# A change to a kernel

A Trainium2 kernel in raw Bass. Each change is traced through the code before it is run; then its result is given, and at the end why.

## The inputs

From the reference program:

~~~python
kernel_name = 'mk_lm_tower_d1_tok_ids512_r4_9efc51'
~~~

The reference program's inputs, by name, type and shape:

~~~text
x: int32 [32, 128]
itok_BS_0_21: int32 [32, 128]
L0_tok_W_embed: float32 [22, 128]
L0_tok_W_proj: float32 [128, 128]
L0_tok_b_proj: float32 [128]
L0_tok_W_gap: float32 [256]
L0_tok_b_gap: float32 [1]
L0_attn_Wq: float32 [8, 16]
L0_attn_Wk: float32 [8, 16]
L0_attn_Wv: float32 [8, 16, 16]
L0_attn_Wm: float32 [128, 128]
L0_ffn_Wg: float32 [128, 8]
L0_ffn_W: float32 [8, 128, 512]
L0_ffn_V: float32 [8, 128, 512]
L0_ffn_W2: float32 [8, 512, 128]
~~~

## The kernel

This version passes the check below. Parts that the changes do not touch are left out, as marked.

~~~python
import concourse.bass as bass
from concourse import mybir
from contextlib import ExitStack
def tower(nc, tok_x, tok_y, we_t, w_proj, b_proj, w_gap, b_gap, iota66, wqk_pl, wv_bd, w_m, w_g, w_up, v_up, w_down,
          eye, below, head_mask, row_consts, rank8, region0, out):
    f32 = mybir.dt.float32
    i32 = mybir.dt.int32
    ALU = mybir.AluOpType
    ACT = mybir.ActivationFunctionType
    AX = mybir.AxisListType
    NB, T, E = 32, 128, 128
    NV = we_t.shape[1]
    H = T // 2
# ... lines 14 to 21 stand in the diff
    ctx = ExitStack()
    with ctx:
        def sb(name, shape, dt=f32):
            return ctx.enter_context(nc.sbuf_tensor(name, shape, dt))
        def pb(name, shape, dt=f32):
            return ctx.enter_context(nc.psum_tensor(name, shape, dt))
        def sem(name):
# ... lines 29 to 35 stand in the diff
        NH, HD = 8, 16
        NQ = NB // 4
        TILES = 2 * NB * T // 128 + NX
        ROW = E + 2
        EPS = 1e-5
        xd_dram = nc.dram_tensor("xd_dram", (NX * REG + 128, ROW), f32).ap()
        y_dram = nc.dram_tensor("y_dram", (2 * NB * T, E), f32).ap()
        fr, bf16 = mybir.dt.float32r, mybir.dt.bfloat16
        V3 = 3 * NV
        wet_sb = sb("wet_sb", [E, NV])
        wproj_sb = sb("wproj_sb", [E, E])
        bproj_sb = sb("bproj_sb", [E, 1])
# ... lines 48 to 55 stand in the diff
        wqk_hi = sb("wqk_hi", [E, 4, 128], fr)
        wqk_lo = sb("wqk_lo", [E, 4, 128], fr)
        wm_hi = sb("wm_hi", [E, E], fr)
        wm_lo = sb("wm_lo", [E, E], fr)
        wg_sb = sb("wg_sb", [E, NX])
        eye_sb = sb("eye_sb", [128, 128])
# ... lines 62 to 67 left out
        run = sb("run", [128, NB + 1, NX])
        tokf = sb("tokf", [128, 2, NB])
        padt = sb("padt", [128, ROW])
        tili = sb("tili", [128, 4, TILES + 8], i32)
        tl = sb("tl", [128, 4, NX])
        ps = pb("ps", [128, 8, 512])
# ... lines 74 to 113 stand in the diff
        wdn = sb("wdn", [128, NX, FC, 2, E], fr)
        def parts_of(c):
            kind, e = c // NX, c % NX
            staged = stage[c % 2][:]
            if kind == 2:
                return wdn[:, e, :, 0, :], wdn[:, e, :, 1, :], staged.rearrange("p (c n) -> p c n", n=E)
            hi, lo = ((wup_hi, wup_lo), (vup_hi, vup_lo))[kind]
            return hi[:, e, :], lo[:, e, :], staged
# ... lines 122 to 128 left out
        on = [sb(f"on{k}", [T, 4, T]) for k in range(2)]
# ... lines 130 to 155 left out
        first = sb("first", [128, 4])
# ... lines 157 to 160 left out
        slot = sb("slot", [128, NQ, 2, 4], i32)
# ... lines 162 to 172 left out
        dest = sb("dest", [128, 4], i32)
# ... lines 174 to 183 left out
        s_cnt = sem("s_cnt")
        s_small = sem("s_small")
        s_smallv = sem("s_smallv")
        s_gyp = sem("s_gyp")
        s_gy = sem("s_gy")
        s_thp = sem("s_thp")
# ... lines 190 to 198 stand in the diff
        s_diff = sem("s_diff")
        s_coef = sem("s_coef")
        s_lnrow = sem("s_lnrow")
        s_ren = sem("s_ren")
# ... lines 203 to 210 stand in the diff
        s_tokx = sem("s_tokx")
        s_thw = [sem(f"s_thw{c}") for c in range(BLKS)]
        s_xntl = sem("s_xntl")
        s_ontl = sem("s_ontl")
# ... lines 215 to 283 left out
        block = ctx.enter_context(nc.Block())
        def need(eng, s, n):
            if n > 0:
                eng.wait_ge(s, n)
        def shifted(t, row, rows, second):
            a = t[:, row:row + rows, 0:H]
            return bass.AP(tensor=a.tensor, offset=a.offset, ap=[a.ap[0], [H + 1, rows], [1, second], [1, H]])
# ... lines 291 to 301 stand in the diff
                piece(n + ahead)
        def quad(piece, n, ahead):
            if (n + ahead) % 4 == 0 and 0 <= n + ahead < NB:
                piece((n + ahead) // 4)
        def pta(n):
            return n + (n + 1) // 2
        def ptd(n):
            return n // 2
        def at_tile(k):
            return slice(k, k + 1) if isinstance(k, int) else bass.ds(k, 1)
# ... lines 312 to 317 stand in the diff
            sp.dma_start(tokx[:], tok_x.partition_broadcast(V3)).then_inc(s_tokx, 16)
            sp.wait_ge(s_thf, NQ)
            sp.wait_ge(s_thr, NQ)
            for c in range(BLKS):
                lo, hi = c * ROWS, min((c + 1) * ROWS, T)
                sp.dma_start(th_dram[0][:, lo:hi, :].rearrange("b i j -> i b j"), thf[lo:hi, :, :]).then_inc(s_thw[c], 16)
                sp.dma_start(th_dram[1][:, T - hi:T - lo, :].rearrange("b i j -> i b j"),
                             thr[T - hi:T - lo, :, :]).then_inc(s_thw[c], 16)
                sp.wait_ge(s_thw[c], 32)
                sp.wait_ge(s_cnt, 2)
                for h in range(2):
# ... lines 329 to 349 stand in the diff
                need(sp, s_e2, q - 1)
                b = slice(4 * q, 4 * q + 4)
                sp.dma_start(h0q[q % 3][:], l_dram[0, b].rearrange("b i j -> i b j")).then_inc(s_ldq[q], 16)
                sp.dma_start(lbq[q % 2][:], l_dram[1, b].rearrange("b i j -> i b j")).then_inc(s_ldq[q], 16)
            def load_weights(c):
                kind, e = c // NX, c % NX
                need(sp, s_whi, c - 1)
                need(sp, s_wlo, c - 1)
# ... lines 358 to 369 left out
            for e in range(NX):
                row = sp.value_load(tili[0:1, 2, e:e + 1], min_val=0, max_val=NX * REG)
                sp.dma_start(xd_dram[bass.ds(row, 128), :], padt[:]).then_inc(s_padw, 16)
# ... lines 373 to 378 left out
            def load(k, c):
                row = sp.value_load(tili[0:1, 0, bass.ds(k, 1)] if not isinstance(k, int) else tili[0:1, 0, k:k + 1],
# ... lines 381 to 384 left out
                sp.dma_start(xrow[c], xd_dram[bass.ds(row, 128), :]).then_inc(s_xr[c], 16)
# ... lines 386 to 392 left out
            for q in range(NQ):
                b = slice(4 * q, 4 * q + 4)
# ... lines 395 to 397 left out
            for q in range(NQ):
                b = slice(4 * q, 4 * q + 4)
# ... lines 400 to 403 left out
        def _(pe):
            def three(dst, a, b, first=True, last=True):
                nc.tensor.matmul(dst, a[0], b[0], start=first, stop=False)
                nc.tensor.matmul(dst, a[0], b[1], start=False, stop=False)
                return nc.tensor.matmul(dst, a[1], b[0], start=False, stop=last)
            pe.wait_ge(s_in, 16 * 6)
            nc.tensor.matmul(ps[:, 0, 0:NV], wproj_sb[:], wet_sb[:], start=True, stop=True).then_inc(s_small, 1)
            pe.wait_ge(s_smallv, 1)
            nc.tensor.matmul(ps[0:NV, 1, 0:NV], zt[:], zt[:], start=True, stop=True)
            nc.tensor.matmul(ps[0:NV, 2, 0:2], zt[:], wgap_sb[:], start=True, stop=True).then_inc(s_small, 1)
            pe.wait_ge(s_smallv, 2)
            pe.wait_ge(s_ohy, 1)
            for q in range(NQ):
                nc.tensor.matmul(ps[0:V3, q, :], gpart[:, :, :].rearrange("p k v -> p (k v)"), ohy[:, 512 * q:512 * q + 512],
                                 start=True, stop=True).then_inc(s_gyp, 1)
            pe.wait_ge(s_oh, 1)
            for q in range(NQ):
                pe.wait_ge(s_gy, q + 1)
                for k in range(4):
                    b = 4 * q + k
                    m = nc.tensor.matmul(ps[:, q, T * k:T * k + T], ohx[:, b * T:b * T + T], gy[:, b * T:b * T + T],
                                         start=True, stop=True)
                m.then_inc(s_thp, 1)
            pe.wait_ge(s_cnt, 3)
            pe.wait_ge(s_thf, 1)
            pe.wait_ge(s_thr, 1)
            pe.wait_ge(s_const, 16 * 10)
            pe.wait_ge(s_thf, 2)
            pe.wait_ge(s_thr, 2)
            nc.tensor.matmul(ps[:, 1, 0:E], raw_v[:], raw_m[:], start=True, stop=True)
# ... lines 434 to 439 stand in the diff
                for k in range(4):
                    m = nc.tensor.transpose(ps[:, 0, T * k:T * k + T], xn[q % 2][:, k, :], eye_sb[:])
                m.then_inc(s_xntp, 1)
            def project(q):
# ... lines 444 to 446 left out
                need(pe, s_msk, q - 4)
                for k in range(4):
                    c = slice(T * k, T * k + T)
# ... lines 450 to 452 left out
            def distances(n):
                q, k = n // 4, n % 4
                g = slice(32 * k, 32 * k + 32)
                pe.wait_ge(s_qk, q + 1)
                need(pe, s_sq, n)
                need(pe, s_mn, n)
# ... lines 459 to 462 left out
            def turn_and_attend(n):
                turned = n - 1
                q, k = turned // 4, turned % 4
                if n < NB:
                    pe.wait_ge(s_p, n + 1)
                    need(pe, s_pta, pta(n))
                    need(pe, s_ptd, ptd(n))
                if n > 0:
                    need(pe, s_pta, pta(n))
                    need(pe, s_ptd, ptd(n))
                    pe.wait_ge(s_va, q + 1)
                    need(pe, s_on, turned)
                for h in range(NH):
                    if n < NB:
                        last = nc.tensor.transpose(ps[:, 5 + h // 4, T * (h % 4):T * (h % 4) + T],
                                                   sq[n % 3][:, T * h:T * h + T], eye_sb[:])
                        if h == NH - 1:
                            last.then_inc(s_ptp, 1)
# ... lines 481 to 486 left out
            def turn_heads(q):
# ... lines 488 to 490 left out
                need(pe, s_x3t, q - 1)
                for k in range(4):
                    m = nc.tensor.transpose(ps[:, 0, T * k:T * k + T], on[q % 2][:, k, :], eye_sb[:])
# ... lines 494 to 539 left out
            def column(k, c):
# ... lines 541 to 544 left out
                nc.tensor.transpose(ps[:, 0, 0:T], xrow[c][:, 0:E], eye_sb[:]).then_inc(s_xcp, 1)
# ... lines 546 to 554 left out
            def turn(k, c):
# ... lines 556 to 559 left out
                for n in range(FC):
                    m = nc.tensor.transpose(ps[:, 5 + 2 * (c % 2), T * n:T * n + T], hid[c % 2][:, T * n:T * n + T],
                                            eye_sb[:])
                m.then_inc(s_htp, 1)
            def down(k, c, e):
# ... lines 565 to 568 left out
                for n in range(FC):
                    b = slice(T * n, T * n + T)
                    low = [hidt_lo[c % 2][:, b], wdn[:, bass.ds(e, 1), n, 0, :].rearrange("p e n -> p (e n)")]
                    both = wdn[:, bass.ds(e, 1), n, :, :].rearrange("p e j n -> p (e j n)")
# ... lines 573 to 585 left out
            def pe_tiles(first, count):
                places = range(count)
                expert = {0: expert_of(first)}
                for n in places:
                    k, c = first + n, n % 4
# ... lines 591 to 608 left out
        def _(act):
            for dst, src in ((wet_sb[:], we_t), (wproj_sb[:], w_proj), (bproj_sb[:], b_proj),
                             (wgap_sb[:], w_gap), (bgap_sb[:], b_gap), (iota_sb[:], iota66)):
                act.dma_start(dst, src).then_inc(s_in, 16)
            for dst, src in ((raw_qk[:], wqk_pl.rearrange("g e c -> e g c")), (raw_v[:], wv_bd), (raw_m[:], w_m),
# ... lines 614 to 619 stand in the diff
            for q in range(8):
                act.wait_ge(s_thp, q + 1)
                nc.scalar.activation(thf[:, 4 * q:4 * q + 4, :],
                                     ps[:, q, :].rearrange("p (b j) -> p b j", j=T), ACT.Copy).then_inc(s_thf, 1)
            act.wait_ge(s_const, 16 * 10)
            nc.scalar.activation(wqk_hi[:], raw_qk[:], ACT.Copy)
            nc.scalar.activation(below_sb[:], raw_below[:], ACT.Copy)
# ... lines 627 to 663 stand in the diff
                act.wait_ge(s_lnv, k)
                nc.scalar.activation(r1[:, c, 0:n, :], lnv[:, c, 0:n, :], ACT.Exp, scale=-0.5).then_inc(s_root, 1)
            rounds = [0]
            def posterior(q):
                act.wait_ge(s_e2, q + 1)
                nc.scalar.activation(h0q[q % 3][:], h0q[q % 3][:], ACT.Exp).then_inc(s_h0, 1)
# ... lines 670 to 675 left out
            def tokens_high(q):
                act.wait_ge(s_xntp, q + 1)
                need(act, s_qkp, q - 1)
                nc.scalar.activation(xnt_hi[q % 2][:], ps[:, 0, :], ACT.Copy).then_inc(s_xnt, 1)
            def values(q):
                need(act, s_o, 4 * q - 4)
                act.wait_ge(s_xn, q + 1)
                nc.scalar.activation(va[q % 2][:, :, :, 0:HD], xn[q % 2][:].rearrange("p b (h d) -> p b h d", d=HD),
                                     ACT.Copy).then_inc(s_va, 1)
            def qk_high(q):
                act.wait_ge(s_qkp, q + 1)
                need(act, s_qk, q)
                nc.scalar.activation(qk_hi[:], ps[:, 2, 0:T], ACT.Copy).then_inc(s_qkh, 1)
            def square(n):
                act.wait_ge(s_mn, n + 1)
                need(act, s_ptp, n - 2)
                nc.scalar.activation(sq[n % 3][:], ps[:, 3:5, :].rearrange("p a n -> p (a n)"),
                                     ACT.Square).then_inc(s_sq, 1)
            def exponentials(n):
                act.wait_ge(s_sub, n + 1)
                nc.scalar.activation(sq[n % 3][:], sq[n % 3][:], ACT.Exp, scale=-1.0 / HD ** 0.5).then_inc(s_p, 1)
            def turned(n):
                act.wait_ge(s_ptp, n + 1)
                need(act, s_o, n - 1)
                nc.scalar.activation(pt[n % 2][:, 0:512], ps[:, 5, :], ACT.Copy).then_inc(s_pta, 1)
                if n % 2 == 0:
                    nc.scalar.activation(pt[n % 2][:, 512:1024], ps[:, 6, :], ACT.Copy).then_inc(s_pta, 1)
            def heads_high(q):
                act.wait_ge(s_ontp, q + 1)
                need(act, s_rp, q)
                nc.scalar.activation(ont_hi[:], ps[:, 0, :], ACT.Copy).then_inc(s_ont, 1)
            def copy_inputs(q):
                act.wait_ge(s_x3, q + 1)
                need(act, s_sent, q - 1)
                nc.scalar.activation(pay[q % 2][:, :, 1, 0:E], pay[q % 2][:, :, 0, 0:E], ACT.Copy).then_inc(s_x3c, 1)
            def inputs(q):
                act.wait_ge(s_x3tp, q + 1)
                need(act, s_lgp, q)
                nc.scalar.activation(x3t[:], ps[:, 0, :], ACT.Copy).then_inc(s_x3t, 1)
            def gates(q):
                act.wait_ge(s_df, q + 1)
                nc.scalar.activation(gate[:, 1, :], gate[:, 0, :], ACT.Exp).then_inc(s_ex, 1)
            def weights_high(c):
                hi, _, staged = parts_of(c)
                act.wait_ge(s_stage[c % 2], 16 * (c // 2 + 1))
                nc.scalar.activation(hi, staged, ACT.Copy).then_inc(s_whi, 1)
# ... lines 722 to 737 left out
            def columns(k, c):
# ... lines 739 to 741 left out
                nc.scalar.activation(xcol_hi[c % 2], ps[:, 0, 0:T], ACT.Copy).then_inc(s_xc, 1)
# ... lines 743 to 747 left out
            def hidden_high(k, c):
# ... lines 749 to 751 left out
                nc.scalar.activation(hidt_hi[c % 2][:], ps[:, 5 + 2 * (c % 2), :], ACT.Copy).then_inc(s_ht, 1)
            def gated_low(k, c):
# ... lines 754 to 757 left out
                nc.scalar.activation(ylow[c % 2], ps[:, 6, E:2 * E], ACT.Copy,
                                     scale=rowgate[:, c:c + 1]).then_inc(s_ylow, 1)
# ... lines 760 to 777 left out
        def _(pool):
            pool.memset(padt[:], 0.0).then_inc(s_pad0, 1)
            pool.wait_ge(s_pad0, 1)
            pool.memset(padt[:, E:E + 1], float(2 * NB * T)).then_inc(s_pad0, 1)
            pool.iota(tili[:, 3, 0:TILES], [[1, TILES]], base=0, channel_multiplier=0)
# ... lines 783 to 815 stand in the diff
                m = mn[:, n % 3, :]
                v = sq[n % 3][:].rearrange("p (h s) -> p h s", s=T)
                pool.wait_ge(s_sq, n + 1)
                pool.tensor_tensor(v, v, bass.AP(tensor=m.tensor, offset=m.offset, ap=[m.ap[0], [1, NH], [0, T]]),
                                   ALU.subtract).then_inc(s_sub, 1)
            def send(q, pairs):
# ... lines 822 to 824 left out
                for k in pairs:
                    for j in range(2):
                        pool.indirect_dma_start(xd_dram, bass.IndirectOffsetOnAxis(slot[:, q, j, k:k + 1], 0),
# ... lines 828 to 832 left out
            def sent(q):
# ... lines 834 to 837 left out
                pool.engine_nop().then_inc(s_sent, 1)
# ... lines 839 to 843 left out
            def scatter(k, c):
# ... lines 845 to 847 left out
                pool.indirect_dma_start(y_dram, bass.IndirectOffsetOnAxis(dest[:, c:c + 1], 0), yrow[c], None,
                                        bounds_check=2 * NB * T - 1, oob_is_err=False).then_inc(s_ys[c], 16)
# ... lines 850 to 853 left out
        def _(dve):
            chain = [0]
            def link(ins):
                chain[0] += 1
                ins.then_inc(s_dv, 1)
                dve.wait_ge(s_dv, chain[0])
            V_ = nc.vector
            dve.wait_ge(s_small, 1)
            V_.tensor_scalar(zt[:], ps[:, 0, 0:NV], bproj_sb[:, 0:1], None, ALU.add).then_inc(s_smallv, 1)
            dve.wait_ge(s_in, 16 * 6)
            dve.wait_ge(s_tok, 16)
            V_.tensor_scalar(ohy[:], toky[:], iota_sb[0:NV, 0:1], None, ALU.is_equal).then_inc(s_ohy, 1)
            dve.wait_ge(s_small, 2)
            V_.tensor_copy(uv[:], ps[0:NV, 2, 0:2])
            link(V_.tensor_copy(gm[:], ps[0:NV, 1, 0:NV]))
            link(V_.tensor_copy(gpart[:, 0, :], gm[:]))
            link(V_.tensor_tensor(gleft[:, 0, :], gm[:], gpart[:, 0, :], ALU.subtract))
            link(V_.tensor_copy(gpart[:, 1, :], gleft[:, 0, :]))
            link(V_.tensor_tensor(gleft[:, 1, :], gleft[:, 0, :], gpart[:, 1, :], ALU.subtract))
# ... lines 873 to 876 left out
            V_.reduce_sum(cnt[:, 1, 0, :], ohy[:, :].rearrange("p (b i) -> p b i", i=T), AX.X).then_inc(s_cnt, 1)
            for q in range(8):
                dve.wait_ge(s_thf, q + 1)
                V_.tensor_copy(thr[:, 4 * q:4 * q + 4, :],
                               ps[:, q, :].rearrange("p (b j) -> p b j", j=T)[:, :, ::-1]).then_inc(s_thr, 1)
            dve.wait_ge(s_oh, 1)
            V_.reduce_sum(cnt[:, 0, 0, :], ohx[0:NV, :].rearrange("p (b i) -> p b i", i=T), AX.X).then_inc(s_cnt, 1)
            dve.wait_ge(s_cnt, 2)
# ... lines 885 to 892 stand in the diff
            dve.wait_ge(s_consts, 2)
# ... lines 894 to 988 stand in the diff
                dve.wait_ge(s_ldq[q], 32)
                link(V_.tensor_tensor(h[:], h[:], thf[:, b, :], ALU.subtract))
                for k in range(4):
                    m = V_.scalar_tensor_tensor(h[:, k, :], h[:, k, :], nvt[:, 4 * q + k:4 * q + k + 1],
                                                lbq[q % 2][:, k, ::-1], ALU.add, ALU.add)
                m.then_inc(s_e2, 1)
            def moments(c, src):
# ... lines 996 to 1001 left out
                m = V_.tensor_scalar(var[:, c, 0, :], mv[:, c, :, 1], EPS, None, ALU.add)
                if c == 0:
                    link(m)
                    m = V_.scalar_tensor_tensor(var[:, 0, 1, :], var[:, 0, 0, :], EPS, mv[:, 0, :, 1], ALU.mult, ALU.add)
                m.then_inc(s_var, 1)
            rounds = [0]
            def inverse_roots(c, n):
# ... lines 1009 to 1011 left out
                link(V_.tensor_tensor(t, r, r, ALU.mult))
                link(V_.tensor_tensor(t, t, y, ALU.mult))
                link(V_.tensor_scalar(t, t, -0.5, 1.5, ALU.mult, ALU.add))
                link(V_.tensor_tensor(r, r, t, ALU.mult))
# ... lines 1016 to 1018 left out
            def first_norms(q):
                h = h0q[q % 3]
                inverse_roots(0, 2)
                for k in range(4):
                    m = V_.tensor_scalar(x1[q % 2][:, k, :], h[:, k, :], mv[:, 0, k, 0:1], r1[:, 0, 0, k:k + 1],
                                         ALU.subtract, ALU.mult)
                link(m)
                need(dve, s_va, q - 1)
                need(dve, s_xntp, q - 1)
                for k in range(4):
                    m = V_.tensor_scalar(xn[q % 2][:, k, :], h[:, k, :], mv[:, 0, k, 0:1], r1[:, 0, 1, k:k + 1],
                                         ALU.subtract, ALU.mult)
                m.then_inc(s_xn, 1)
                V_.tensor_tensor(h1[:, 4 * q:4 * q + 4, :], h[:], x1[q % 2][:], ALU.add).then_inc(s_hx, 1)
            def tokens_low(q):
                dve.wait_ge(s_xnt, q + 1)
                need(dve, s_qkp, q - 1)
                V_.tensor_tensor(xnt_lo[q % 2][:], ps[:, 0, :], xnt_hi[q % 2][:].bitcast(f32),
                                 ALU.subtract).then_inc(s_xntl, 1)
            def queries_keys(q):
                dve.wait_ge(s_qkh, q + 1)
                need(dve, s_d, 4 * q - 4)
# ... lines 1041 to 1044 left out
                V_.tensor_tensor(kx[q % 2][:].rearrange("p (h s) -> p h s", s=T), each(qk_k[:], NH),
                                 over(mask_sb[:], T), ALU.mult).then_inc(s_qk, 1)
            def nearest(n):
# ... lines 1048 to 1051 left out
                V_.tensor_tensor(mn[:, n % 3, :], rc[:, 0, :], rc[:, 0, :], ALU.mult).then_inc(s_mn, 1)
# ... lines 1053 to 1057 left out
            def normalise(n):
# ... lines 1059 to 1063 left out
                V_.tensor_tensor(on[q % 2][:, k, :].rearrange("p (h d) -> p h d", d=HD), o[:, :, 0:HD],
                                 over(rc[:, 1, :], HD), ALU.mult).then_inc(s_on, 1)
            def heads_low(q):
                dve.wait_ge(s_ont, q + 1)
                need(dve, s_rp, q)
                V_.tensor_tensor(ont_lo[:], ps[:, 0, :], ont_hi[:].bitcast(f32), ALU.subtract).then_inc(s_ontl, 1)
            def residual(q):
                dve.wait_ge(s_rp, q + 1)
                b = slice(4 * q, 4 * q + 4)
                V_.tensor_tensor(h1[:, b, :], h1[:, b, :], ps[:, 1, :].rearrange("p (b j) -> p b j", j=T),
                                 ALU.add).then_inc(s_h1, 1)
# ... lines 1075 to 1089 left out
            def choose(q):
# ... lines 1091 to 1095 left out
                V_.tensor_tensor(msk[:], ohk[:, 0], ohk[:, 1], ALU.add).then_inc(s_msk, 1)
                V_.tensor_tensor(gate[:, 0, :], top[:, 1, :], top[:, 0, :], ALU.subtract).then_inc(s_df, 1)
# ... lines 1098 to 1119 left out
            def weights_low(c):
                hi, lo, staged = parts_of(c)
                dve.wait_ge(s_whi, c + 1)
                V_.tensor_tensor(lo, staged, hi.bitcast(f32), ALU.subtract).then_inc(s_wlo, 1)
# ... lines 1124 to 1142 left out
            V_.tensor_copy(tili[:, 2, 0:NX], run[:, NB, :]).then_inc(s_counts, 1)
# ... lines 1144 to 1158 left out
            def hidden(k, c):
# ... lines 1160 to 1163 left out
                V_.tensor_tensor(hid[c % 2], act_up[c % 2], ps[:, 3 + c % 2, :], ALU.mult).then_inc(s_hid, 1)
# ... lines 1165 to 1170 left out
            def column_low(k, c):
# ... lines 1172 to 1174 left out
                V_.tensor_tensor(xcol_lo[c % 2], ps[:, 0, 0:T], xcol_hi[c % 2].bitcast(f32),
                                 ALU.subtract).then_inc(s_xcl, 1)
            def hidden_low(k, c):
# ... lines 1178 to 1180 left out
                V_.tensor_tensor(hidt_lo[c % 2][:], ps[:, 5 + 2 * (c % 2), :], hidt_hi[c % 2][:].bitcast(f32),
                                 ALU.subtract).then_inc(s_htl, 1)
            def gated(k, c):
# ... lines 1184 to 1186 left out
                V_.scalar_tensor_tensor(yrow[c], ps[:, 6, 0:E], rowgate[:, c:c + 1], ylow[c % 2], ALU.mult,
                                        ALU.add).then_inc(s_y, 1)
# ... lines 1189 to 1207 left out
            for q in range(NQ):
                b = slice(4 * q, 4 * q + 4)
                dve.wait_ge(s_yl[q], 32)
                V_.tensor_tensor(h1[:, b, :], h1[:, b, :], ya[q], ALU.add).then_inc(s_fin, 1)
                dve.wait_ge(s_fin, 2 * q + 1)
                V_.tensor_tensor(h1[:, b, :], h1[:, b, :], yb[q], ALU.add).then_inc(s_fin, 1)
# ... lines 1214 to 1265 left out
~~~

## The check

Each version is built for the chip and then run in the instruction-level simulator with its race detector on. The run must end, and the outputs must be finite and agree with the reference within bounds. A version can fail by a data race, a semaphore race, a deadlock, NaN or inf, wrong values, a read of memory that it has not written, or a refusal by the build. The simulator fills memory that was never written with NaN and refuses most reads of bytes that still belong to an earlier tile.

## Change 1, to the kernel above

~~~diff
--- before.py
+++ after.py
@@ -14,8 +14,11 @@
     ROWS = 26
     BLKS = 5
     STEPS = ROWS * BLKS
-    GR = 1
-    NG = ROWS // GR
+    SKEW = 2
+    LAG = 2
+    PART = 4
+    PARTS = -(-ROWS // PART)
+    RT = STEPS + 3
     NEG = -100000000.0
     X0 = 2.0 ** -60
     LNX0 = 60.0 * 0.6931471805599453
@@ -29,7 +32,6 @@
             return ctx.enter_context(nc.semaphore(name))
         th_dram = nc.dram_tensor("th_dram", (2, NB, T, T), f32).ap()
         l_dram = nc.dram_tensor("l_dram", (2, NB, T, T), f32).ap()
-        v_dram = nc.dram_tensor("v_dram", (NB,), f32).ap()
         REG = NB * T + 128
         NX, F = 8, 512
         FC = F // 128
@@ -48,8 +50,8 @@
         wgap_sb = sb("wgap_sb", [E, 2])
         bgap_sb = sb("bgap_sb", [128, 1])
         iota_sb = sb("iota_sb", [V3, 1])
-        gap = sb("gap", [128, 1])
-        vtot = sb("vtot", [128, NB])
+        n2a = sb("n2a", [128, 1])
+        offs = sb("offs", [128, 1])
         nvt = sb("nvt", [128, NB])
         thf = sb("thf", [T, NB, T])
         h1 = thf
@@ -74,40 +76,40 @@
         align = ExitStack()
         def al(name, shape, dt=f32):
             return align.enter_context(nc.sbuf_tensor(name, shape, dt))
-        M = al("M", [128, STEPS + 2, H + 1])
-        X = al("X", [128, STEPS + 2, H + 1])
+        MX = al("MX", [128, 2, RT, H + 1])
+        M, X = MX[:, 0], MX[:, 1]
+        TH = al("TH", [128, STEPS, H + 1])
         C = al("C", [128, 2, H])
-        N = al("N", [128, ROWS, H])
-        first_use = ExitStack()
-        toky = first_use.enter_context(nc.sbuf_tensor("toky", [NV, NB * T], i32))
-        first_use.close()
-        C3 = al("C3", [128, ROWS, 3, H])
         U = al("U", [128, 2, 2, H])
         V = al("V", [128, 2, H])
-        LNX = al("LNX", [128, ROWS, H + 1])
         lrow = al("lrow", [128, H + 1])
+        ledge = al("ledge", [128, 1])
         x0row = al("x0row", [128, H + 1])
         raw_qk = al("raw_qk", [E, 4, 128])
         raw_v = al("raw_v", [E, E])
         raw_m = al("raw_m", [E, E])
         raw_below = al("raw_below", [128, 128])
+        ones_f = al("ones_f", [128, 128])
         tokid = al("tokid", [128, 2, NB], i32)
+        bgap2 = al("bgap2", [128, 1])
         zt = al("zt", [E, NV])
         gm = al("gm", [NV, NV])
         gpart = al("gpart", [NV, 3, NV], bf16)
         gleft = al("gleft", [NV, 2, NV])
         uv = al("uv", [NV, 2])
         cnt = al("cnt", [NV, 2, 4, NB])
+        zdiag = al("zdiag", [128, NB])
+        thr = al("thr", [T, NB, T])
+        gy = al("gy", [V3, NB * T], bf16)
         onehot = ExitStack()
+        toky = onehot.enter_context(nc.sbuf_tensor("toky", [NV, NB * T], i32))
         tokx = onehot.enter_context(nc.sbuf_tensor("tokx", [V3, NB * T], i32))
         ohx = onehot.enter_context(nc.sbuf_tensor("ohx", [V3, NB * T], bf16))
         ohy = onehot.enter_context(nc.sbuf_tensor("ohy", [NV, NB * T], bf16))
-        gy = onehot.enter_context(nc.sbuf_tensor("gy", [V3, NB * T], bf16))
-        onehot.enter_context(nc.sbuf_tensor("gap_to_thr", [128, 2 * STEPS * H - NB * T - 5 * NB * T // 2], f32))
-        thr = onehot.enter_context(nc.sbuf_tensor("thr", [T, NB, T], f32))
         onehot.close()
-        TH = al("TH", [128, STEPS, H])
-        TAS = al("TAS", [128, STEPS, H])
+        N = al("N", [128, ROWS, H])
+        C3 = al("C3", [128, ROWS, 3, H])
+        LNX = al("LNX", [128, 3 * ROWS, H])
         align.close()
         wup_hi, wup_lo, vup_hi, vup_lo = (
             sb(n, [128, NX, F], fr) for n in ("wup_hi", "wup_lo", "vup_hi", "vup_lo"))
@@ -190,9 +192,8 @@
         s_thf = sem("s_thf")
         s_thr = sem("s_thr")
         s_th = [sem(f"s_th{c}") for c in range(BLKS)]
-        s_pad = sem("s_pad")
         s_gap = sem("s_gap")
-        s_tas = sem("s_tas")
+        s_edge = sem("s_edge")
         s_init = sem("s_init")
         s_gauge = sem("s_gauge")
         s_lin = sem("s_lin")
@@ -203,8 +204,9 @@
         s_lnx = sem("s_lnx")
         s_l = sem("s_l")
         s_lst = sem("s_lst")
-        s_vst = sem("s_vst")
-        s_v = sem("s_v")
+        s_lend = sem("s_lend")
+        s_zd = sem("s_zd")
+        s_zp = sem("s_zp")
         s_e2 = sem("s_e2")
         s_out = sem("s_out")
         s_ohy = sem("s_ohy")
@@ -291,11 +293,33 @@
         def cells(t, s, lo, hi):
             return t[:, s, lo:hi]
         def span(c, h):
-            lo, hi = max(c * ROWS, h), min((c + 1) * ROWS, T + h)
+            lo, hi = max(c * ROWS, SKEW * h), min((c + 1) * ROWS, T + SKEW * h)
             return lo, hi
         def lane_rows(t, d, h, lo, hi):
-            a = t[d, :, lo - h:hi - h, :] if d == 0 else t[d, :, T - (hi - h):T - (lo - h), :][:, ::-1, :]
+            lo, hi = lo - SKEW * h, hi - SKEW * h
+            a = t[d, :, lo:hi, :] if d == 0 else t[d, :, T - hi:T - lo, :][:, ::-1, :]
             return a[:, :, H * h:H * h + H]
+        def slot_of(s):
+            return s % (3 * ROWS)
+        def part_rows(i, c):
+            return i * ROWS + PART * c + 1, i * ROWS + min(PART * c + PART, ROWS) + 1
+        def edge_rows(i, k):
+            of_m = i * ROWS + k + 1 if k <= ROWS - 3 else None
+            of_x = i * ROWS + k - LAG + 1 if 0 <= k - LAG <= ROWS - 3 else None
+            return of_m, of_x
+        m_edge, x_edge, edges = {}, {}, 0
+        for i in range(BLKS):
+            for k in range(ROWS + LAG):
+                of_m, of_x = edge_rows(i, k)
+                if of_m or of_x:
+                    edges += 1
+                if of_m:
+                    m_edge[of_m + SKEW] = edges
+                if of_x:
+                    x_edge[of_x + SKEW] = edges
+            if i < BLKS - 1:
+                edges += 1
+                m_edge[i * ROWS + ROWS + SKEW] = edges
         STEPS_OF_ATTENTION = range(-18, NB + 19)
         def pair(piece, n, ahead):
             if 0 <= n + ahead < NB:
@@ -312,6 +336,7 @@
         def round_of(k, c):
             return 16 * (k // 4 + 1) if isinstance(k, int) else (k - c) * 4 + 16
         CHUNKS = 3 * NX
+        STORED = 16 * (4 * BLKS + 2)
         @block.sync
         def _(sp):
             sp.dma_start(toky[:], tok_y.partition_broadcast(NV)).then_inc(s_tok, 16)
@@ -329,21 +354,26 @@
                     lo, hi = span(c, h)
                     for d in range(2):
                         lane = 64 * h + 32 * d
-                        sp.dma_start(TH[lane:lane + 32, lo:hi, :],
+                        sp.dma_start(TH[lane:lane + 32, lo:hi, 1:H + 1],
                                      lane_rows(th_dram, d, h, lo, hi)).then_inc(s_th[c], 16)
-            for c in range(BLKS):
-                sp.wait_ge(s_l, c + 1)
+            def store_rows(c, first, end):
                 for h in range(2):
                     lo, hi = span(c, h)
+                    lo, hi = max(lo, c * ROWS + first), min(hi, c * ROWS + end)
+                    if lo >= hi:
+                        continue
                     for d in range(2):
                         lane = 64 * h + 32 * d
                         sp.dma_start(lane_rows(l_dram, d, h, lo, hi),
-                                     LNX[lane:lane + 32, lo - c * ROWS:hi - c * ROWS, 1:H + 1]).then_inc(s_lst, 16)
-            sp.dma_start(v_dram.rearrange("(b o) -> b o", o=1),
-                         LNX[64:96, T - (BLKS - 1) * ROWS, H:H + 1]).then_inc(s_vst, 16)
-            sp.wait_ge(s_vst, 16)
-            sp.dma_start(vtot[:, :], v_dram.partition_broadcast(128)).then_inc(s_v, 16)
-            sp.wait_ge(s_lst, 16 * 4 * BLKS)
+                                     LNX[lane:lane + 32, slot_of(lo):slot_of(lo) + hi - lo, :]).then_inc(s_lst, 16)
+            for c in range(BLKS - 1):
+                sp.wait_ge(s_l, PARTS * (c + 1))
+                store_rows(c, 0, ROWS)
+            sp.wait_ge(s_l, PARTS * BLKS - 1)
+            store_rows(BLKS - 1, 0, PART * (PARTS - 1))
+            sp.wait_ge(s_lend, 1)
+            store_rows(BLKS - 1, PART * (PARTS - 1), ROWS)
+            sp.wait_ge(s_lst, STORED)
             def load_quad(q):
                 need(sp, s_hx, q - 2)
                 need(sp, s_xn, q - 2)
@@ -434,6 +464,9 @@
             nc.tensor.matmul(ps[:, 0, 0:1], cnt[:, 0].rearrange("p r b -> p (r b)"), uv[:, 0:1], start=True, stop=False)
             nc.tensor.matmul(ps[:, 0, 0:1], cnt[:, 1].rearrange("p r b -> p (r b)"), uv[:, 1:2],
                              start=False, stop=True).then_inc(s_small, 1)
+            pe.wait_ge(s_zd, 1)
+            pe.wait_ge(s_gap, 1)
+            nc.tensor.matmul(ps[:, 0, 0:NB], ones_f[64:96, :], zdiag[64:96, :], start=True, stop=True).then_inc(s_zp, 1)
             def turn_tokens(q):
                 pe.wait_ge(s_xn, q + 1)
                 need(pe, s_x3t, q - 4)
@@ -614,6 +647,7 @@
                              (wg_sb[:], w_g), (eye_sb[:], eye), (raw_below[:], below), (mask_sb[:], head_mask),
                              (rowc_sb[:], row_consts), (rank8_sb[:], rank8), (region_sb[:], region0)):
                 act.dma_start(dst, src).then_inc(s_const, 16)
+            nc.scalar.preload_act_table_set("natural_log_exp_and_others")
             for q in range(8):
                 act.wait_ge(s_gyp, q + 1)
                 nc.scalar.activation(gy[:, 512 * q:512 * q + 512], ps[0:V3, q, :], ACT.Copy).then_inc(s_gy, 1)
@@ -627,37 +661,51 @@
             act.wait_ge(s_small, 3)
             nc.scalar.activation(wm_hi[:], ps[:, 1, 0:E], ACT.Copy).then_inc(s_wraw, 1)
             act.wait_ge(s_gap, 1)
-            act.wait_ge(s_pad, 1)
-            act.wait_ge(s_cnt, 2)
-            act.wait_ge(s_init, 1)
-            def left_scores(c):
-                act.wait_ge(s_th[c], 64)
-                if c == 2:
-                    for b in range(BLKS):
-                        act.wait_ge(s_thw[b], 32)
-                r = slice(c * ROWS, (c + 1) * ROWS)
-                nc.scalar.activation(TAS[:, r, 0:1], M[:, r, 0:1], ACT.Identity, bias=gap[:, 0:1],
-                                     scale=0.0).then_inc(s_tas, 1)
-                nc.scalar.activation(TAS[:, r, 1:H], TH[:, r, 0:H - 1], ACT.Identity,
-                                     bias=gap[:, 0:1]).then_inc(s_tas, 1)
-            left_scores(0)
-            left_scores(1)
+            act.wait_ge(s_init, 3)
+            def coefficients(s, k):
+                act.wait_ge(s_diff, 2 * s + 1)
+                nc.scalar.activation(C3[:, k, 0, :], C3[:, k, 0, :], ACT.Exp, bias=n2a[:, 0:1]).then_inc(s_coef, 1)
+                act.wait_ge(s_diff, 2 * s + 2)
+                nc.scalar.activation(C3[:, k, 1:3, :], C3[:, k, 1:3, :], ACT.Exp).then_inc(s_coef, 1)
+            def to_right_half(i, k):
+                of_m, of_x = edge_rows(i, k)
+                if of_m:
+                    act.wait_ge(s_gauge, 3 * of_m)
+                if of_x:
+                    act.wait_ge(s_lin, 3 * of_x)
+                if of_m and of_x:
+                    a, b = MX[0:64, 0, of_m, H:H + 1], MX[64:128, 0, of_m + SKEW, 0:1]
+                    apart = (RT - (of_m - of_x)) * (H + 1)
+                    nc.scalar.activation(bass.AP(tensor=b.tensor, offset=b.offset, ap=[b.ap[0], [apart, 2]]),
+                                         bass.AP(tensor=a.tensor, offset=a.offset, ap=[a.ap[0], [apart, 2]]),
+                                         ACT.Copy).then_inc(s_edge, 1)
+                elif of_m:
+                    nc.scalar.activation(M[64:128, of_m + SKEW, 0:1], M[0:64, of_m, H:H + 1], ACT.Copy).then_inc(s_edge, 1)
+                elif of_x:
+                    nc.scalar.activation(X[64:128, of_x + SKEW, 0:1], X[0:64, of_x, H:H + 1], ACT.Copy).then_inc(s_edge, 1)
+            def logs(i, c):
+                first, end = part_rows(i, c)
+                act.wait_ge(s_lin, 3 * (end - 1))
+                need(act, s_lst, 64 * (i - 2))
+                at = slot_of(first - 1)
+                nc.scalar.activation(LNX[:, at:at + end - first, :], X[:, first:end, 1:H + 1], ACT.Ln).then_inc(s_lnx, 1)
             for i in range(BLKS):
-                for g in range(NG):
-                    r = slice(GR * g, GR * g + GR)
-                    act.wait_ge(s_diff, i * (2 * NG) + 2 * g + 1)
-                    nc.scalar.activation(C3[:, r, 0, :], C3[:, r, 0, :], ACT.Exp).then_inc(s_coef, 1)
-                    act.wait_ge(s_diff, i * (2 * NG) + 2 * g + 2)
-                    nc.scalar.activation(C3[:, r, 1:3, :], C3[:, r, 1:3, :], ACT.Exp,
-                                         bias=gap[:, 0:1]).then_inc(s_coef, 1)
-                act.wait_ge(s_lin, i * (4 * ROWS) + 4 * ROWS - 1)
-                nc.scalar.activation(lrow[:, :], cells(X, i * ROWS + ROWS, 0, H + 1), ACT.Ln).then_inc(s_lnrow, 1)
-                act.wait_ge(s_ren, i * 2 + 4)
-                need(act, s_lst, i * 64)
-                nc.scalar.activation(LNX[:, :, :], X[:, bass.ds(i * ROWS + 1, ROWS), :], ACT.Ln).then_inc(s_lnx, 1)
-                if i + 2 < BLKS:
-                    left_scores(i + 2)
-            nc.scalar.preload_act_table_set("natural_log_exp_and_others")
+                last = i * ROWS + ROWS
+                for k in range(ROWS + LAG):
+                    if k < ROWS:
+                        coefficients(i * ROWS + k, k)
+                    to_right_half(i, k)
+                    done = k - LAG + 1
+                    if done > 0 and done % PART == 0:
+                        logs(i, done // PART - 1)
+                if i < BLKS - 1:
+                    act.wait_ge(s_lin, 3 * last - 3)
+                    nc.scalar.activation(ledge[0:64, :], X[0:64, last - 1, H:H + 1], ACT.Ln).then_inc(s_lnrow, 1)
+                    act.wait_ge(s_lin, 3 * last)
+                    nc.scalar.activation(lrow[:, :], cells(X, last, 0, H + 1), ACT.Ln).then_inc(s_lnrow, 1)
+                    act.wait_ge(s_ren, 3 * i + 3)
+                    nc.scalar.activation(M[64:128, last + SKEW, 0:1], M[0:64, last, H:H + 1], ACT.Copy).then_inc(s_edge, 1)
+                logs(i, PARTS - 1)
             def root(k, c, n):
                 act.wait_ge(s_var, k)
                 nc.scalar.activation(lnv[:, c, 0:n, :], var[:, c, 0:n, :], ACT.Ln).then_inc(s_lnv, 1)
@@ -783,33 +831,44 @@
             pool.memset(ones_sb[:], 1.0).then_inc(s_consts, 1)
             pool.iota(tokid[:], [[NB * T, 2], [T, NB]], base=0, channel_multiplier=1).then_inc(s_consts, 1)
             pool.memset(M[:, :, 0:1], NEG)
-            pool.memset(M[:, 0, 1:H + 1], NEG)
             pool.memset(x0row[:], X0)
             pool.memset(X[:, :, 0:1], X0)
-            pool.memset(X[:, 0, 1:H + 1], X0).then_inc(s_init, 1)
+            pool.memset(X[:, 0, 1:H + 1], X0)
+            pool.memset(ones_f[:], 1.0)
+            pool.memset(TH[:, :, 0:1], 0.0).then_inc(s_init, 1)
             pool.wait_ge(s_init, 1)
-            pool.memset(M[0:64, 0, 0:1], 0.0).then_inc(s_init, 1)
-            pool.wait_ge(s_thp, 8)
-            pool.wait_ge(s_cnt, 2)
-            pool.memset(TH[64:128, 0, :], NEG)
-            pool.memset(TH[0:64, T:STEPS, :], 0.0)
-            pool.memset(TH[64:128, T + 1:STEPS, :], 0.0).then_inc(s_pad, 1)
+            pool.memset(M[0:64, 0, 1:H + 1], NEG)
+            pool.memset(M[0:64, 0, 0:1], 0.0)
+            pool.memset(TH[0:64, T:STEPS, 1:H + 1], 0.0).then_inc(s_init, 1)
+            pool.wait_ge(s_init, 2)
+            pool.memset(M[64:128, 0, 1:H + 1], 0.0)
+            pool.memset(TH[64:128, 0, 1:H + 1], 0.0)
+            pool.memset(TH[64:128, 1, 1:H + 1], NEG).then_inc(s_init, 1)
+            def add_gauge(i, c):
+                first, end = part_rows(i, c)
+                at = slot_of(first - 1)
+                pool.wait_ge(s_lnx, PARTS * i + c + 1)
+                pool.tensor_tensor(LNX[:, at:at + end - first, :], LNX[:, at:at + end - first, :],
+                                   M[:, first:end, 1:H + 1], ALU.add).then_inc(s_l, 1)
             for i in range(BLKS):
-                for g in range(NG):
-                    r = slice(GR * g, GR * g + GR)
-                    n = N[:, r, :]
-                    pool.wait_ge(s_gauge, i * (4 * ROWS) + (4 * GR * (g + 1) - 1))
-                    pool.tensor_tensor(C3[:, r, 0:2, :], shifted(M, i * ROWS + GR * g, GR, 2),
+                for k in range(ROWS):
+                    s = i * ROWS + k
+                    n = N[:, k, :]
+                    pool.wait_ge(s_gauge, 3 * s + 2)
+                    pool.tensor_tensor(C3[:, k, 0:2, :], shifted(M, s, 1, 2),
                                        bass.AP(tensor=n.tensor, offset=n.offset,
-                                               ap=[n.ap[0], [H, GR], [0, 2], [1, H]]),
+                                               ap=[n.ap[0], [H, 1], [0, 2], [1, H]]),
                                        ALU.subtract).then_inc(s_diff, 1)
-                    pool.tensor_tensor(C3[:, r, 2, :], M[:, bass.ds(i * ROWS + GR * g + 1, GR), 0:H], n,
-                                       ALU.subtract).then_inc(s_diff, 1)
-                if i < BLKS - 1:
-                    pool.wait_ge(s_lnx, i + 1)
-                    pool.tensor_tensor(LNX[:, :, :], LNX[:, :, :], M[:, i * ROWS + 1:i * ROWS + ROWS + 1, :],
-                                       ALU.add).then_inc(s_l, 1)
-            pool.wait_ge(s_lst, 16 * 4 * BLKS)
+                    pool.wait_ge(s_gauge, 3 * s + 3)
+                    pool.tensor_tensor(C3[:, k, 2, :], M[:, s + 1, 0:H], n, ALU.subtract).then_inc(s_diff, 1)
+                    if k == 1 and i > 0:
+                        add_gauge(i - 1, PARTS - 1)
+                    done = k - LAG
+                    if done > 0 and done % PART == 0:
+                        add_gauge(i, done // PART - 1)
+                for c in range((ROWS - 1 - LAG) // PART, PARTS - 1):
+                    add_gauge(i, c)
+            pool.wait_ge(s_lst, STORED)
             for r in range(2):
                 pool.memset(va[r][:, :, :, HD:HD + 1], 1.0).then_inc(s_consts, 1)
             def below_least(n):
@@ -885,8 +944,9 @@
             for k in range(1, 4):
                 m = V_.tensor_copy(cnt[:, :, k, :], cnt[:, :, 0, :])
             m.then_inc(s_cnt, 1)
+            link(V_.tensor_scalar(bgap2[:], bgap_sb[:], -2.0, None, ALU.mult))
             dve.wait_ge(s_small, 3)
-            V_.tensor_scalar(gap[:], ps[:, 0, 0:1], 1.0 / T, bgap_sb[:, 0:1], ALU.mult, ALU.add).then_inc(s_gap, 1)
+            V_.tensor_scalar(n2a[:], ps[:, 0, 0:1], -2.0 / T, bgap2[:, 0:1], ALU.mult, ALU.add).then_inc(s_gap, 1)
             dve.wait_ge(s_wraw, 1)
             V_.tensor_tensor(wqk_lo[:], raw_qk[:], wqk_hi[:].bitcast(f32), ALU.subtract)
             V_.tensor_tensor(wm_lo[:], ps[:, 1, 0:E], wm_hi[:].bitcast(f32), ALU.subtract)
@@ -894,95 +954,89 @@
             V_.tensor_copy(tokf[:], tokid[:])
             V_.tensor_copy(run[:, 0, :], region_sb[:]).then_inc(s_consts, 1)
             dve.wait_ge(s_gap, 1)
-            dve.wait_ge(s_init, 2)
+            V_.tensor_scalar(offs[:], n2a[:], -1.0, LNX0, ALU.mult, ALU.add)
+            dve.wait_ge(s_init, 3)
             dve.wait_ge(s_consts, 3)
-            dve.engine_nop().then_inc(s_ren, 1)
-            dve.engine_nop().then_inc(s_ren, 1)
             def row(t, s):
                 return cells(t, s, 1, H + 1)
             for i in range(BLKS):
                 def gauge(k):
                     s = i * ROWS + k
-                    done = i * (4 * ROWS) + 4 * k
                     c = C[:, k % 2, :]
                     def best_from_above():
-                        if k == 0:
-                            dve.wait_ge(s_ren, i * 2 + 2)
-                            dve.wait_ge(s_tas, 2 * i + 2)
-                        else:
-                            dve.wait_ge(s_gauge, done - 1)
-                        nc.vector.scalar_tensor_tensor(c, row(M, s), gap[:, 0:1], cells(M, s, 0, H),
+                        if k == 0 and i > 0:
+                            dve.wait_ge(s_ren, 3 * i)
+                        need(dve, s_gauge, 3 * s)
+                        nc.vector.scalar_tensor_tensor(c, cells(M, s, 0, H), n2a[:, 0:1], row(M, s),
                                                        ALU.add, ALU.max).then_inc(s_gauge, 1)
                     def best_of_row():
-                        dve.wait_ge(s_gauge, done + 1)
-                        nc.vector.tensor_tensor_scan(N[:, k, :], cells(TAS, s, 0, H), c,
+                        if k == 0:
+                            dve.wait_ge(s_th[i], 64)
+                        dve.wait_ge(s_gauge, 3 * s + 1)
+                        if s + 1 in m_edge:
+                            dve.wait_ge(s_edge, m_edge[s + 1])
+                        nc.vector.tensor_tensor_scan(N[:, k, :], cells(TH, s, 0, H), c,
                                                      cells(M, s + 1, 0, 1), ALU.add,
                                                      ALU.max).then_inc(s_gauge, 1)
                     def add_theta():
-                        dve.wait_ge(s_gauge, done + 2)
-                        nc.vector.tensor_tensor(row(M, s + 1), N[:, k, :], cells(TH, s, 0, H),
+                        dve.wait_ge(s_gauge, 3 * s + 2)
+                        nc.vector.tensor_tensor(row(M, s + 1), N[:, k, :], cells(TH, s, 1, H + 1),
                                                 ALU.add).then_inc(s_gauge, 1)
-                    def to_right_half():
-                        if k < ROWS - 1:
-                            dve.wait_ge(s_gauge, done + 3)
-                            nc.vector.tensor_copy(M[64:128, bass.ds(s + 2, 1), 0:1],
-                                                  M[0:64, bass.ds(s + 1, 1), H:H + 1]).then_inc(s_gauge, 1)
-                    return [best_from_above, best_of_row, add_theta, to_right_half]
+                    return [best_from_above, best_of_row, add_theta]
                 def linear(k):
                     s = i * ROWS + k
-                    done = i * (4 * ROWS) + 4 * k
                     def weigh():
-                        if k % GR == 0:
-                            dve.wait_ge(s_coef, i * (2 * NG) + 2 * (k // GR) + 2)
-                        if k == 0:
-                            dve.wait_ge(s_ren, i * 2 + 2)
-                        else:
-                            dve.wait_ge(s_lin, done - 1)
+                        dve.wait_ge(s_coef, 2 * s + 2)
+                        if k == 0 and i > 0:
+                            dve.wait_ge(s_ren, 3 * i)
+                        need(dve, s_lin, 3 * s)
                         x = shifted(X, s, 1, 2)
                         x = bass.AP(tensor=x.tensor, offset=x.offset, ap=[x.ap[0], x.ap[2], x.ap[3]])
                         nc.vector.tensor_tensor(U[:, k % 2], x, C3[:, k, 0:2, :], ALU.mult).then_inc(s_lin, 1)
                     def add():
-                        dve.wait_ge(s_lin, done + 1)
+                        dve.wait_ge(s_lin, 3 * s + 1)
                         nc.vector.tensor_tensor(V[:, k % 2, :], U[:, k % 2, 0, :], U[:, k % 2, 1, :],
                                                 ALU.add).then_inc(s_lin, 1)
                     def scan():
-                        dve.wait_ge(s_lin, done + 2)
+                        dve.wait_ge(s_lin, 3 * s + 2)
+                        if s + 1 in x_edge:
+                            dve.wait_ge(s_edge, x_edge[s + 1])
                         nc.vector.tensor_tensor_scan(row(X, s + 1), C3[:, k, 2, :], V[:, k % 2, :],
                                                      cells(X, s + 1, 0, 1), ALU.mult,
                                                      ALU.add).then_inc(s_lin, 1)
-                    def to_right_half():
-                        if k < ROWS - 1:
-                            dve.wait_ge(s_lin, done + 3)
-                            nc.vector.tensor_copy(X[64:128, bass.ds(s + 2, 1), 0:1],
-                                                  X[0:64, bass.ds(s + 1, 1), H:H + 1]).then_inc(s_lin, 1)
-                    return [weigh, add, scan, to_right_half]
-                LAG = 3
+                    return [weigh, add, scan]
                 for k in range(ROWS + LAG):
                     a = gauge(k) if k < ROWS else []
                     b = linear(k - LAG) if k >= LAG else []
-                    for n in range(4):
+                    for n in range(3):
                         if a:
                             a[n]()
                         if b:
                             b[n]()
                 last = i * ROWS + ROWS
-                dve.wait_ge(s_lnrow, i + 1)
-                nc.vector.scalar_tensor_tensor(cells(M, last, 0, H + 1), lrow[:, :], LNX0,
-                                               cells(M, last, 0, H + 1), ALU.add, ALU.add).then_inc(s_gauge, 1)
-                nc.vector.tensor_copy(cells(X, last, 0, H + 1), x0row[:]).then_inc(s_lin, 1)
-                dve.wait_ge(s_gauge, i * (4 * ROWS) + 4 * ROWS)
-                dve.wait_ge(s_lin, i * (4 * ROWS) + 4 * ROWS)
-                nxt = last + 1
-                nc.vector.tensor_copy(M[64:128, bass.ds(nxt, 1), 0:1], M[0:64, bass.ds(last, 1), H:H + 1]).then_inc(s_ren, 1)
-                nc.vector.tensor_copy(X[64:128, bass.ds(nxt, 1), 0:1], X[0:64, bass.ds(last, 1), H:H + 1]).then_inc(s_ren, 1)
-            dve.wait_ge(s_lnx, BLKS)
-            V_.tensor_tensor(LNX[:, :, :], LNX[:, :, :], M[:, STEPS - ROWS + 1:STEPS + 1, :], ALU.add).then_inc(s_l, 1)
+                if i < BLKS - 1:
+                    dve.wait_ge(s_lnrow, 2 * i + 1)
+                    nc.vector.scalar_tensor_tensor(M[64:128, last + 1, 0:1], ledge[0:64, :], LNX0,
+                                                   M[0:64, last - 1, H:H + 1], ALU.add, ALU.add).then_inc(s_ren, 1)
+                    dve.wait_ge(s_lnrow, 2 * i + 2)
+                    nc.vector.scalar_tensor_tensor(cells(M, last, 0, H + 1), lrow[:, :], LNX0,
+                                                   cells(M, last, 0, H + 1), ALU.add, ALU.add).then_inc(s_ren, 1)
+                    nc.vector.tensor_copy(cells(X, last, 0, H + 1), x0row[:]).then_inc(s_ren, 1)
+            lo, hi = part_rows(BLKS - 1, PARTS - 1)
+            at = slot_of(lo - 1)
+            dve.wait_ge(s_lnx, PARTS * BLKS)
+            V_.tensor_tensor(LNX[:, at:at + hi - lo, :], LNX[:, at:at + hi - lo, :],
+                             M[:, lo:hi, 1:H + 1], ALU.add).then_inc(s_lend, 1)
+            dve.wait_ge(s_lend, 1)
+            z = slot_of(T - 1 + SKEW)
+            V_.tensor_scalar(zdiag[64:96, :], eye_sb[64:96, 64:96], LNX[64:96, z, H - 1:H], None,
+                             ALU.mult).then_inc(s_zd, 1)
             def over(a, n):
                 return bass.AP(tensor=a.tensor, offset=a.offset, ap=[a.ap[0], a.ap[1], [0, n]])
             def each(a, n):
                 return bass.AP(tensor=a.tensor, offset=a.offset, ap=[a.ap[0], [0, n], a.ap[1]])
-            dve.wait_ge(s_v, 16)
-            link(V_.tensor_scalar(nvt[:], vtot[:], -1.0, LNX0, ALU.mult, ALU.add))
+            dve.wait_ge(s_zp, 1)
+            link(V_.tensor_scalar(nvt[:], ps[:, 0, 0:NB], -1.0, offs[:, 0:1], ALU.mult, ALU.add))
             def log_posterior(q):
                 b = slice(4 * q, 4 * q + 4)
                 h = h0q[q % 3]
~~~

### Trace

1. The diff in order.
- Constants: SKEW=2, LAG=2, PART=4, PARTS=7, RT=133; `v_dram` goes.
- SBUF: `MX` holds M and X; TH gets 65 columns; TAS goes; `thr` and `gy` get their own space; N, C3 and a 78-slot LNX now overlay `toky/tokx/ohx/ohy`; new `ones_f`, `zdiag`, `ledge`, `n2a`, `offs`.
- Semaphores: `s_edge`, `s_lend`, `s_zd`, `s_zp` come; `s_pad`, `s_tas`, `s_vst`, `s_v` go.
- Helpers: `span`, `slot_of`, `part_rows`, `edge_rows`, and the edge tables.
- SP: stores go out per block, the last one in two pieces, `STORED=16*22`.
- PE: a matmul of `ones_f` and `zdiag` into bank 0.
- ACT: coefficients, edge copies, logs by parts, renormalisation.
- Pool: new init, diffs, `add_gauge`.
- DVE: three instructions per step, renormalisation, `zdiag`, `nvt`.

2. Space. MX takes 2·133·65·4 = 69160 B, TH 33800, `thr` 16384, `gy` 8192, and the one-hot group 49152. N+C3+LNX = 6656+19968+19968 = 46592, inside the group. The corresponding old sum was 168584 and the new one is 176688, about 8 KiB more. The full total cannot be formed, as persistent declarations are left out.

3. Does a new overlay hit a live tile? DVE writes N after `s_gap`, which follows `s_small` 3 and the count matmuls. DVE has also passed `s_thf` up to 8, hence `s_thp` 8, so PE's reads of `ohx` are over, and `s_oh` is waited. Pool reaches C3 through `s_gauge`, ACT reaches LNX through `s_lin`. These overlays are ordered.

4. Initial rows. The left half has M[0,0]=0 and the rest of row 0 NEG. The right half is two rows late: columns 1 to H of row 0 are 0, TH row 0 is 0, columns 1 to H of TH row 1 are NEG. Step 0 gives finite row 1; step 1 gives N finite and M[2,1:]=NEG. Column 0 of row 2 keeps NEG, which equals left M[0,H]. `exp(NEG - n)` is 0, not NaN. X in these rows grows by a factor of roughly 130 per step for two steps from 2^-60, so it stays finite. TH rows 128,129 of the left half are zeroed; the right half is loaded for rows 2..129. Every read row has a writer.

5. Gauge algebra. Each cell is shifted by a(i+j), so the diagonal carries `n2a = -2a` and the other moves nothing. Forward plus backward minus Z loses 2a; `offs = -n2a + LNX0` restores it. The C3 pieces are M[s,0:H] with the bias, M[s,1:H+1], and M[s+1,0:H], all less N, which match the three moves.

6. Edge copies. `of_m` runs over rows 1..24 of block 0 and goes to rows 3..26; `of_x` is two behind. The paired AP step is (133-2)·65 for source and destination alike, landing on X row `of_m-2`. The wait `s_gauge >= 3*of_m` is the count after step of_m-1. Row 25 goes to 27 through `ledge`; row 26 goes to 28 after `s_ren` 3i+3. X rows 27 and 28 keep their memset X0, as the new gauge needs. Both SBUF tensor inputs of the `ledge` instruction start at partition 0, so the quadrant hazard of two-input Vector instructions does not arise.

7. Can the loops deadlock? ACT at k=5 logs part 0 and needs `s_lin` 12, the end of linear(3), which DVE issues at its k=5. Gauge step 5 needs the edge to row 6, issued by ACT at k=3. Pool adds part 0 at k=6, part 4 at k=22, then part 5 from `range(5, 6)`, then part 6 at the next block's k=1. ACT logs part 5 at k=25 and part 6 after renormalisation. Counts agree: 7 per block, and 34 from Pool in all, which is `PARTS*BLKS - 1`. No cycle appears.

8. Final count of stores. Blocks 0..3 give 4 DMAs each. Block 4 has rows 104..127 for both halves, 4 DMAs, then rows 128..129 for the right half only, 2 DMAs. That is 22, equal to `STORED/16`.

9. Who protects LNX from reuse? Block i writes 26 slots of a 78-slot ring, those of block i-3. The guard is `need(act, s_lst, 64 * (i - 2))`: for i=3 the value is 64, for i=4 it is 128. Block 0 contributes exactly 4·16 = 64. Which increments can be outstanding at the i=3 wait? SP runs `sp.wait_ge(s_l, PARTS * (c + 1))` then `store_rows(c, 0, ROWS)` with no wait on `s_lst` between blocks. `s_l` reaches 14 when Pool runs `add_gauge(1, 6)` at k=1 of block 2. So block 1's four DMAs, worth another 64 on the same `s_lst`, are issued long before ACT reaches logs(3, 0).

10. Does one queue order them? The Trainium skill's DMA page says completion is not FIFO per issuing engine, and that two DMAs in flight sharing one semaphore let a later one's early increments fill an earlier one's count. So `s_lst >= 64` can be met by part of block 0 and part of block 1. At i=4 the wait for 128 has block 2's 64 as rivals, and `s_l` 21 came at k=1 of block 3. The former guard, `need(act, s_lst, i * 64)`, waited for every store issued so far, because block i's store needed block i's log. The new guard is a partial count on a shared semaphore. The ACT write into slots 0..25 is likewise not proved after block 0's reads.

11. Remaining place: after `s_lst` reaches STORED, Pool memsets `va` and SP loads quads while DVE may read LNX for `zdiag` and PE may read `ones_f`. STORED follows `s_lend`, not `s_zp`. Whether those addresses overlap depends on declarations left out, so this stays open as a second possible race.

12. Weighing. The arithmetic, counts and edge order hold. The shared `s_lst` threshold in block 3 is ambiguous on every schedule as far as ordering goes, and it is met before the tail. The overlay at the tail is only possible. The forecast is a semaphore race at the `s_lst` wait in `logs`.

Verdict before the run: it fails with a semaphore race (chance of passing: 17 in 100).

### Result

The version failed with a semaphore race.

~~~text
SemaphoreRace: Activation (I-4041) waits for semaphore $127 s_lst >= 64, which can be met by SP (I-97) (incremented it to 16), SP (I-98) (incremented it to 32), SP (I-99) (incremented it to 48), SP (I-100) (incremented it to 64) and also by SP (I-107) (incremented it to 144), SP (I-108) (incremented it to 160), SP (I-109) (incremented it to 176), SP (I-110) (incremented it to 192): on hardware the wait may pass after either.
~~~

## Trying a fix

Steps 9 and 10 found it: ACT's 64 counts block 0 (I-97 to I-100); I-107 to I-110, at 144 to 192, are block 2's stores, likewise unordered. SP must drain before each next block. Step 11's tail readers, which STORED does not cover, get an `s_zp` wait.

~~~diff
--- before.py
+++ after.py
@@ -369,4 +369,5 @@
             for c in range(BLKS - 1):
                 sp.wait_ge(s_l, PARTS * (c + 1))
+                need(sp, s_lst, 64 * c)
                 store_rows(c, 0, ROWS)
             sp.wait_ge(s_l, PARTS * BLKS - 1)
@@ -375,4 +376,5 @@
             store_rows(BLKS - 1, PART * (PARTS - 1), ROWS)
             sp.wait_ge(s_lst, STORED)
+            sp.wait_ge(s_zp, 1)
             def load_quad(q):
                 need(sp, s_hx, q - 2)
@@ -870,4 +872,5 @@
                     add_gauge(i, c)
             pool.wait_ge(s_lst, STORED)
+            pool.wait_ge(s_zp, 1)
             for r in range(2):
                 pool.memset(va[r][:, :, :, HD:HD + 1], 1.0).then_inc(s_consts, 1)
~~~

Block 1 is issued only after 64 and block 2 only after 128, so neither ACT threshold has a rival. STORED still totals 22 DMAs. The `s_zp` waits need only DVE and PE work that precedes the tail loads, so no cycle appears, and no space or semaphore is added. The risk is an overlay in left-out declarations or a value error that the first fault hid. Chance of passing: 77 in 100.

The patched version gave wrong values.

~~~text
output 0 (32, 128, 128): relative error 2.050e-02 (under 2e-2 is asked for); farthest at (9, 116, 14): -2.4144725799560547 for -11.900784492492676
~~~

### A second try, on top of the first

The first fault is gone: the race detector now passes and a second fault shows. The relative error 2.050e-02 only just misses 2e-2, so a broken recurrence is unlikely. Recounting the edges, the renormalisation and `offs` gives the right algebra. What remains is likely rounding. The change stores M as the score less a(i+j), which on the diagonal adds up to 256 times the gap to the magnitude that fp32 must hold; the larger rounding likely swings an expert choice at cells like (9, 116, 14). The horizontal move must stay free, but the row term may have the other sign: less a(j-i) makes the diagonal free and charges only the vertical move, with +2a. The reversed lanes cancel the shift, and Z carries none, so `offs` is `LNX0` alone.

~~~diff
--- before.py
+++ after.py
@@ -667,7 +667,7 @@
             def coefficients(s, k):
                 act.wait_ge(s_diff, 2 * s + 1)
-                nc.scalar.activation(C3[:, k, 0, :], C3[:, k, 0, :], ACT.Exp, bias=n2a[:, 0:1]).then_inc(s_coef, 1)
+                nc.scalar.activation(C3[:, k, 1, :], C3[:, k, 1, :], ACT.Exp, bias=n2a[:, 0:1]).then_inc(s_coef, 1)
                 act.wait_ge(s_diff, 2 * s + 2)
-                nc.scalar.activation(C3[:, k, 1:3, :], C3[:, k, 1:3, :], ACT.Exp).then_inc(s_coef, 1)
+                nc.scalar.activation(C3[:, k, 0:3:2, :], C3[:, k, 0:3:2, :], ACT.Exp).then_inc(s_coef, 1)
             def to_right_half(i, k):
                 of_m, of_x = edge_rows(i, k)
@@ -948,7 +948,7 @@
                 m = V_.tensor_copy(cnt[:, :, k, :], cnt[:, :, 0, :])
             m.then_inc(s_cnt, 1)
-            link(V_.tensor_scalar(bgap2[:], bgap_sb[:], -2.0, None, ALU.mult))
+            link(V_.tensor_scalar(bgap2[:], bgap_sb[:], 2.0, None, ALU.mult))
             dve.wait_ge(s_small, 3)
-            V_.tensor_scalar(n2a[:], ps[:, 0, 0:1], -2.0 / T, bgap2[:, 0:1], ALU.mult, ALU.add).then_inc(s_gap, 1)
+            V_.tensor_scalar(n2a[:], ps[:, 0, 0:1], 2.0 / T, bgap2[:, 0:1], ALU.mult, ALU.add).then_inc(s_gap, 1)
             dve.wait_ge(s_wraw, 1)
             V_.tensor_tensor(wqk_lo[:], raw_qk[:], wqk_hi[:].bitcast(f32), ALU.subtract)
@@ -958,5 +958,5 @@
             V_.tensor_copy(run[:, 0, :], region_sb[:]).then_inc(s_consts, 1)
             dve.wait_ge(s_gap, 1)
-            V_.tensor_scalar(offs[:], n2a[:], -1.0, LNX0, ALU.mult, ALU.add)
+            V_.tensor_scalar(offs[:], n2a[:], 0.0, LNX0, ALU.mult, ALU.add)
             dve.wait_ge(s_init, 3)
             dve.wait_ge(s_consts, 3)
@@ -971,5 +971,5 @@
                             dve.wait_ge(s_ren, 3 * i)
                         need(dve, s_gauge, 3 * s)
-                        nc.vector.scalar_tensor_tensor(c, cells(M, s, 0, H), n2a[:, 0:1], row(M, s),
+                        nc.vector.scalar_tensor_tensor(c, row(M, s), n2a[:, 0:1], cells(M, s, 0, H),
                                                        ALU.add, ALU.max).then_inc(s_gauge, 1)
                     def best_of_row():
~~~

Counts, waits and space stay as they were; the three moves again match their coefficients, and every first row stays finite. For a negative gap the stored scores shrink near the diagonal, which should bring the error back under 2e-2. The gap's sign and the margin of the kernel before the change are not printed, and expert choices are chaotic, so the pass is far from certain. The stepped slice is a small build risk. Chance of passing: 56 in 100.

The patched version passed the check.

The run confirms both patches together; the patched version was not run on a chip. The `s_lst` wait cures the race but gives up overlap between stores of successive blocks. The first try said that SP must drain before each next block, which is stricter than the rule: a semaphore of its own for each block's stores would also remove the race. Even with the shared semaphore the wait for 192 before block 3 is not needed, because SP issues block 3 after it has waited for 128, the larger of ACT's two thresholds. The `s_zp` waits guess at left-out declarations, and no run tested them alone. That the second patch cures rounding is likely, not shown: neither gap sign nor an error split is printed. `n2a` now holds +2a, so its name misleads.

## Why change 1 failed

The deciding rule is in the Trainium skill's DMA page: completion is not FIFO per issuing engine, and increments from a later DMA can fill the count of an earlier one. A chip could be harmed too: ACT could overwrite ring slots 0 to 25 while a block 0 store still reads them (no chip run).

The kernel before the change used `need(act, s_lst, i * 64)`, the total of all stores issued so far, since block i's store needed block i's log. No later increment could stand in.

The first try's run then showed wrong values just over the bound. The rule there is that a gauge which is exact in algebra still sets the size of the stored fp32 numbers, and so their rounding. The run after the sign of the row term was turned fits that cause, but does not isolate it.

The trace in hindsight. The forecast was right. Steps 9 and 10 decided it, with the right wait and the right rule. One detail of step 4 is false: X in the right half grows by up to about 130 only in step 0. In step 1, M[2, 0:H] is NEG, so the scan coefficient `C3[:, k, 2, :]` is exp of a huge negative number, which is 0, and the row at most about doubles. Its conclusion that X stays finite holds. A detail of step 6 is false for the destination: the paired copy reads X row `of_m-2` but writes X row `of_m`, which is `of_x + SKEW`. Step 9 was incomplete: for the i=3 wait it counted only block 1's 64, while the message names block 2's stores. Step 10 left out block 3's stores in the same way for the i=4 wait, since `s_l` reaches 28 at k=1 of block 4.

Step 5 checked the algebra of the gauge but not the size of the stored scores, and step 12 let "the arithmetic" hold on that ground; the first try's run missed the bound on values. The tail doubt of step 11 rested on left-out declarations. The patched version adds `s_zp` waits there, so its pass does not tell whether they were needed.

To carry over. When a guard on a semaphore shared by several DMAs is relaxed from the total issued so far to an older partial total, check that every increment which the wait does not count is ordered after the wait or after the increments that it counts. When a change rescales or shifts stored values, weigh their rounding as well as the algebra.
